# A change to a kernel

A Trainium2 kernel in Tile. Each change is traced through the code before it is run; then its result is given, and at the end why.

## The kernel

This version passes the check below.

~~~python
import math
from contextlib import ExitStack
from functools import partial
import concourse.bass as bass
import concourse.tile as tile
from concourse import mybir
from concourse.bass import ds, ts
from concourse.masks import make_identity
from concourse._compat import with_exitstack
F32 = mybir.dt.float32
U8 = mybir.dt.uint8
AF = mybir.ActivationFunctionType
ALU = mybir.AluOpType
P = 128
HEADS = 32
LN_EPS = 1e-5
MASKED = 3.0e38
NO_SCORE = 1.0e38
@with_exitstack
def xattn_kernel(
    ctx: ExitStack,
    tc: tile.TileContext,
    x: bass.AP,
    kv: bass.AP,
    mask: bass.AP,
    wq_: bass.AP,
    woT: bass.AP,
    gamma: bass.AP,
    beta: bass.AP,
    out: bass.AP,
):
    nc = tc.nc
    B, S, D = x.shape
    T = mask.shape[2]
    HD = D // HEADS
    NC = D // P
    NQ = NC
    NH = P // HD
    NS = S // P
    NT = T // P
    NO = D // 512
    K = 32
    NA = P // K
    NI = T // (2 * K)
    assert NH == 4 and NS == 2 and NT == 2 and S == 256 and T == 256 and NA == 4
    NEG_SCALE = -1.0 / math.sqrt(HD)
    N = B * NQ
    const = ctx.enter_context(tc.tile_pool(name="const", bufs=1))
    xp = ctx.enter_context(tc.tile_pool(name="xp", bufs=2))
    rp = ctx.enter_context(tc.tile_pool(name="rp", bufs=4))
    lnp = ctx.enter_context(tc.tile_pool(name="lnp", bufs=2))
    kp = ctx.enter_context(tc.tile_pool(name="kp", bufs=2))
    vp = ctx.enter_context(tc.tile_pool(name="vp", bufs=2))
    atp = ctx.enter_context(tc.tile_pool(name="atp", bufs=3))
    ep = ctx.enter_context(tc.tile_pool(name="ep", bufs=4))
    ptp = ctx.enter_context(tc.tile_pool(name="ptp", bufs=3))
    asp = ctx.enter_context(tc.tile_pool(name="asp", bufs=2))
    up = ctx.enter_context(tc.tile_pool(name="up", bufs=1))
    sm = ctx.enter_context(tc.tile_pool(name="sm", bufs=8))
    dram = ctx.enter_context(tc.tile_pool(name="dram", bufs=1, space=bass.MemoryType.DRAM))
    PS = bass.MemoryType.PSUM
    ps_s = ctx.enter_context(tc.tile_pool(name="ps_s", bufs=4, space=PS))
    ps_v = ctx.enter_context(tc.tile_pool(name="ps_v", bufs=2, space=PS))
    ps_q = ctx.enter_context(tc.tile_pool(name="ps_q", bufs=1, space=PS))
    ps_o = ctx.enter_context(tc.tile_pool(name="ps_o", bufs=1, space=PS))
    NK = D // P // 2
    ring = const.tile([P, NK, NK, P], F32, tag="ring", name="ring")
    ident = ring[:, 0, 0, :]
    make_identity(nc, ident)
    mhalf = const.tile([P, NS], F32, tag="mhalf", name="mhalf")
    nc.gpsimd.memset(mhalf, -0.5)
    ctx.enter_context(tc.manual_schedule())
    busy = ps_s.tile([P, P], F32, tag="sc", name="busy")
    for _ in range(29):
        nc.tensor.transpose(busy, ident, ident)
    xs, ks, vs, rs = {}, {}, {}, {}
    def load_x(b, s, h=None):
        if b not in xs:
            xs[b] = xp.tile([P, NS, D], F32, tag="x", name=f"x_{b}")
        cols = ds(0, D) if h is None else ts(h, 512)
        nc.sync.dma_start(xs[b][:, s, cols], x[b, ts(s, P), cols])
    def load_k(n):
        b, g = divmod(n, NQ)
        ks[n] = kp.tile([P, 2, T], F32, tag="k", name=f"k_{n}")
        nc.sync.dma_start(
            ks[n], kv[b, g // 2, :, : 2 * T].rearrange("p (g t) -> p g t", g=2)
        )
    def load_v(n):
        b, g = divmod(n, NQ)
        vs[n] = vp.tile([P, NI, P], F32, tag="v", name=f"v_{n}")
        nc.sync.dma_start(
            vs[n],
            kv[b, g // 2, :, ds(2 * T + n % 2 * NI * P, NI * P)].rearrange("p (i v) -> p i v", i=NI),
        )
    def load_res(b, s, h):
        rs[b, s, h] = rp.tile([P, 512], F32, tag="r", name=f"r_{b}_{s}_{h}")
        nc.sync.dma_start(rs[b, s, h], x[b, ts(s, P), ts(h, 512)])
    gam = const.tile([P, NC], F32, tag="gam", name="gam")
    bet = const.tile([P, NC], F32, tag="bet", name="bet")
    gs = const.tile([P, NC], F32, tag="gs", name="gs")
    qa = const.tile([P, NQ, S + 1], F32, tag="qa", name="qa")
    wq = const.tile([P, NC, NC, P], F32, tag="wq", name="wq")
    sums_x = const.tile([P, 2, NK, NA, K], F32, tag="sx", name="sx")
    kept = {
        name: dram.tile([P, NK, NK * P], F32, tag=name, name=f"kept_{name}")
        for name in ("T1", "T3")
    }
    w_t4 = const.tile([P, NK, NK, P], F32, tag="t4", name="t4")
    wo = const.tile([P, 7, NK, 512], F32, tag="wo", name="wo")
    B11, B21, B22, T1, T2, T3, T4 = range(7)
    B12 = T1
    def load_wq(o):
        nc.sync.dma_start(wq[:, o], wq_[o])
    def load_wo(which, pair):
        k, h = {B11: (0, 0), B21: (1, 0), B12: (0, 1), B22: (1, 1)}[which]
        rows = woT[ds((NK * k + 2 * pair) * P, 2 * P), ts(h, 512)]
        nc.sync.dma_start(
            wo[:, which, ts(pair, 2)], rows.rearrange("(c p) q -> p c q", c=2)
        )
    def sum_wo(which, c):
        a, b, op = {
            T3: (B22, B12, ALU.subtract), T2: (T3, B11, ALU.add),
            T4: (B21, T2, ALU.subtract), T1: (B12, B11, ALU.subtract),
        }[which]
        nc.gpsimd.tensor_tensor(wo[:, which, c], wo[:, a, c], wo[:, b, c], op)
    mks = {}
    def load_mask(b):
        mk = sm.tile([P, 2, T], U8, tag="mk", name=f"mk_{b}", bufs=1)
        nc.sync.dma_start(mk, mask[:, b : b + 2].to_broadcast([P, 2, T]))
        mks[b], mks[b + 1] = mk[:, 0], mk[:, 1]
    nc.scalar.dma_start(gam, gamma)
    nc.scalar.dma_start(bet, beta)
    for s in range(NS):
        for h in range(2):
            load_x(0, s, h)
    load_wq(0)
    load_k(0)
    load_mask(0)
    load_x(1, 0)
    load_wq(1)
    load_x(1, 1)
    for o in range(2, 5):
        load_wq(o)
    load_k(2)
    load_v(0)
    load_v(1)
    for o in range(5, 8):
        load_wq(o)
    for which, pair in ((B12, 0), (B22, 0), (B11, 0), (B12, 1), (B22, 1), (B11, 1)):
        load_wo(which, pair)
    xnTs, mvs, rstds = {}, {}, {}
    sts = {}
    def ln_stats(b, s, parts=range(3), later=None):
        if s == 0 and 0 in parts:
            mvs[b] = sm.tile([P, NS, 2], F32, tag="mv", name=f"mv_{b}", bufs=2)
            rstds[b] = sm.tile([P, NS], F32, tag="rstd", name=f"rstd_{b}", bufs=2)
        if 0 in parts:
            sts[b, s] = sm.tile([P, 2, 6], F32, tag="st", name=f"st_{b}_{s}", bufs=2)
        for h in range(2):
            if h in parts:
                nc.vector.bn_stats(sts[b, s][:, h, :], xs[b][:, s, ts(h, 512)])
        if 2 not in parts:
            return
        nc.vector.bn_aggr(mvs[b][:, s, :], sts[b, s].rearrange("p h k -> p (h k)"))
        ve = sm.tile([P, 1], F32, tag="ve", name=f"ve_{b}_{s}", bufs=2)
        nc.vector.tensor_scalar(ve, mvs[b][:, s, 1:2], LN_EPS, None, ALU.add)
        def pow_():
            nc.gpsimd.tensor_tensor(rstds[b][:, s : s + 1], ve, mhalf[:, :1], ALU.pow)
        if later is None:
            pow_()
        else:
            later.append(pow_)
    def ln_norm(b, s, engine):
        if engine is nc.scalar:
            shift = sm.tile([P, 1], F32, tag="shift", name=f"shift_{b}_{s}", bufs=2)
            nc.gpsimd.tensor_scalar(
                shift, mvs[b][:, s, 0:1], rstds[b][:, s : s + 1], -1.0, ALU.mult, ALU.mult
            )
            engine.activation(
                xs[b][:, s, :], xs[b][:, s, :], AF.Identity,
                bias=shift, scale=rstds[b][:, s : s + 1],
            )
            return
        engine.tensor_scalar(
            xs[b][:, s, :], xs[b][:, s, :], mvs[b][:, s, 0:1], rstds[b][:, s : s + 1],
            ALU.subtract, ALU.mult,
        )
    xnT0 = lnp.tile([P, NC, S + 1], F32, tag="xnT", name="xnT_0")
    xnTs[0] = lambda c: xnT0[:, c, :]
    px0 = {}
    def transpose_x0(s):
        for g in range(2):
            px0[s, g] = ps_v.tile([P, NC // 2, P], F32, tag="pv", name=f"px0_{s}_{g}")
            for i in range(NC // 2):
                nc.tensor.transpose(
                    px0[s, g][:, i, :], xs[0][:, s, ts(NC // 2 * g + i, P)], ident
                )
    def copy_x0(s, c, engine):
        to, pt = xnT0[:, c, ts(s, P)], px0[s, c // (NC // 2)][:, c % (NC // 2), :]
        g, b = gam[:, c : c + 1], bet[:, c : c + 1]
        if engine is nc.scalar:
            nc.scalar.activation(to, pt, AF.Identity, bias=b, scale=g)
        else:
            nc.vector.tensor_scalar(to, pt, g, b, ALU.mult, ALU.add)
    def first_q(s, chunks=range(NC)):
        if s == 0:
            pqs[0] = ps_q.tile([P, 512], F32, tag="pq", name="pq_0")
        cols = ds(0, P) if s == 0 else ds(P, P + 1)
        for c in chunks:
            nc.tensor.matmul(
                pqs[0][:, cols], wq[:, 0, c, :], xnT0[:, c, cols],
                start=(c == chunks[0]), stop=(c == chunks[-1]),
            )
        nc.scalar.activation(qa[:, 0, cols], pqs[0][:, cols], AF.Copy, scale=NEG_SCALE)
    xes, px1 = {}, {}
    def transpose_x1(p):
        if p == 0:
            tile_ = lnp.tile([P, NC * (S + 1)], F32, tag="xnT", name="xnT_1")
            px1["to"] = tile_[:, : NC * S].rearrange("p (c t) -> p c t", c=NC)
            xnTs[1] = lambda c: px1["to"][:, c, :]
        pt = px1[p] = ps_v.tile([P, 2, S], F32, tag="pv", name=f"px1_{p}")
        for i in range(2):
            for s in range(NS):
                nc.tensor.transpose(pt[:, i, ts(s, P)], xs[1][:, s, ts(2 * p + i, P)], ident)
    def copy_x1(p):
        nc.scalar.copy(px1["to"][:, ts(p, 2), :], px1.pop(p))
    def blocks_x(b, s):
        if s == 0:
            xes[b] = xp.tile([P, NA, NC, NS, K], F32, tag="x", name=f"xe_{b}")
        nc.vector.transpose(
            xes[b][:, :, :, s, :],
            xs[b][:, s, :].rearrange("p (c q k) -> p q c k", c=NC, q=NA),
        )
    def move_x(b, part):
        if 0 in part:
            tile_ = lnp.tile([P, NC * (S + 1)], F32, tag="xnT", name=f"xnT_{b}")
            xnT = tile_[:, : NC * S].rearrange(
                "p (a c s k) -> p a c s k", a=NA, c=NC, s=NS
            )
            to_move[b] = xnT
            xnTs[b] = lambda c: xnT[:, :, c, :, :]
        for i in part:
            a, q = i % NA, (i + i // NA) % NA
            nc.sync.dma_start(to_move[b][ts(q, K), a], xes[b][ts(a, K), q])
    to_move, pqs = {}, {}
    def make_q(n, second=False, chunks=range(NC)):
        b, o = divmod(n, NQ)
        if chunks[0] == 0:
            if second:
                bank = ps_o.tile([P, 512], F32, tag="po", name=f"pq_{n}")
            else:
                bank = ps_q.tile([P, 512], F32, tag="pq", name=f"pq_{n}")
            pqs[n] = bank[:, : S + 1] if b == 0 else bank[:, :S]
        for c in chunks:
            nc.tensor.matmul(
                pqs[n], wq[:, o, c, :], xnTs[b](c), start=(c == 0), stop=(c == NC - 1),
            )
    def copy_q(n):
        b, o = divmod(n, NQ)
        if b == 0:
            nc.scalar.activation(qa[:, o], pqs.pop(n), AF.Copy, scale=NEG_SCALE)
        elif b == 1:
            nc.scalar.activation(
                qa[:, o, :S], pqs.pop(n), AF.Identity, bias=qa[:, o, S : S + 1],
            )
        else:
            nc.scalar.activation(
                qa[:, o, :S].rearrange("p (s a k) -> p a s k", s=NS, a=NA),
                pqs.pop(n).rearrange("p (a s k) -> p a s k", s=NS, a=NA),
                AF.Identity, bias=qa[:, o, S : S + 1],
            )
    def fold(o):
        nc.gpsimd.tensor_tensor(
            wq[:, o], wq[:, o], gs.unsqueeze(2).to_broadcast([P, NC, P]), ALU.mult
        )
    SPLIT = 3
    SOON, LATE = 0, NK
    W_AT = {"B12": (SOON, 0), "B22": (SOON, NK), "B11": (LATE, 0), "B21": (LATE, NK),
            "T2": (SOON, 0), "T3": (SOON, 0)}
    def weights(name, o):
        if name == "ring":
            return ring[:, o]
        if name == "T4":
            return w_t4[:, o]
        first, k = W_AT[name]
        return wq[:, first + o, ds(k, NK)]
    def sum_wq(to, o):
        to, a, b, op = {
            "T1": ("ring", "B12", "B11", ALU.subtract), "T3": ("T3", "B22", "B12", ALU.subtract),
            "T2": ("T2", "T3", "B11", ALU.add), "T4": ("T4", "B21", "T2", ALU.subtract),
        }[to]
        nc.gpsimd.tensor_tensor(weights(to, o), weights(a, o), weights(b, o), op)
    def keep_wq(name, half):
        pair = ts(half, 2)
        if name == "T1":
            nc.sync.dma_start(kept[name][:, pair], ring[:, pair].rearrange("p o c q -> p o (c q)"))
        else:
            first, k = W_AT[name]
            nc.sync.dma_start(
                kept[name][:, pair].rearrange("p o (c q) -> p o c q", c=NK),
                wq[:, ds(first + 2 * half, 2), ds(k, NK)],
            )
    def load_ring(name, half):
        pair = ts(half, 2)
        nc.sync.dma_start(ring[:, pair].rearrange("p o c q -> p o (c q)"), kept[name][:, pair])
    Q_PRODUCTS = (
        ("S1", "ring", True), ("S4", "B22", False), ("A11", "B11", True), ("S2", "T2", False),
        ("S3", "ring", False), ("A22", "T4", False), ("A12", "B21", True),
    )
    def x_part(b, name):
        if name in ("S1", "S3"):
            return sums_x[:, 0]
        if name == "S2":
            return sums_x[:, 1]
        s, k = {"A11": (0, 0), "A12": (0, 1), "A21": (1, 0), "A22": (1, 1), "S4": (1, 0),
                "P1": (0, 0)}[name]
        return to_move[b][:, :, ts(k, NK), s, :].rearrange("p a c k -> p c a k")
    def sum_x(b, name):
        one, two, op = {
            "S1": ("A21", "A22", ALU.add), "S2": ("S1", "A11", ALU.subtract),
            "S4": ("A12", "S2", ALU.subtract), "S3": ("A22", "S2", ALU.subtract),
        }[name]
        nc.gpsimd.tensor_tensor(x_part(b, name), x_part(b, one), x_part(b, two), op)
    def query_product(b, p):
        name, which, begins = Q_PRODUCTS[p]
        if begins:
            pqs[b] = ps_q.tile([P, NK, P], F32, tag="pq", name=f"pq_{b}_{name}")
        x_ = x_part(b, name)
        for o in range(NK):
            w = weights(which, o)
            for c in range(NK):
                nc.tensor.matmul(
                    pqs[b][:, o, :], w[:, c], x_[:, c], start=begins and o + c == 0,
                    stop=c == NK - 1, skip_group_check=True,
                )
    def copy_product(b, p):
        first, s = ((SOON, 1), (SOON, 0), (LATE, 0), (SOON, 0), (SOON, 1), (LATE, 1), (LATE, 0))[p]
        to = qa[:, first : first + NK, ts(s, P)]
        if p in (0, 1, 2, 5):
            for o in range(NK):
                nc.scalar.activation(
                    x_part(b, "P1")[:, o] if p == 2 else to[:, o],
                    pqs[b][:, o, :].rearrange("p (a k) -> p a k", a=NA) if p == 2 else pqs[b][:, o, :],
                    AF.Identity, bias=qa[:, first + o, S : S + 1],
                )
        elif p == 6:
            nc.vector.tensor_tensor(
                to.rearrange("p o (a k) -> p o a k", a=NA),
                pqs[b].rearrange("p o (a k) -> p o a k", a=NA), x_part(b, "P1"), ALU.add,
            )
        else:
            nc.vector.tensor_tensor(to, pqs[b], to, ALU.add)
    mbs, scs, pTs, pvs, ats, pos = {}, {}, {}, {}, {}, {}
    def mask_bias(b):
        mbs[b] = sm.tile([P, T], F32, tag="mb", name=f"mb_{b}", bufs=1)
        nc.vector.tensor_scalar(mbs[b], mks.pop(b), 1.0, -MASKED, ALU.subtract, ALU.mult)
    def scores(n, part=range(NS)):
        if 0 in part:
            scs[n] = [
                ps_s.tile([P, NS, T], F32, tag="sc", name=f"sc_{n}_{j}") for j in range(NH)
            ]
        for s in part:
            for j in range(NH):
                r = slice(j * HD, (j + 1) * HD)
                nc.tensor.matmul(
                    scs[n][j][:, s, :], qa[r, n % NQ, ts(s, P)], ks[n - n % 2][r, n % 2, :],
                    start=True, stop=True,
                )
    def softmax(*args):
        for _ in softmax_parts(*args):
            pass
    tails = []
    def softmax_parts(n, copies=(), ahead=(), between=(), hooks={}, fill=()):
        fill = list(fill)
        def fill_in():
            if fill:
                fill.pop(0)()
        pss = scs[n]
        pT = pTs[n] = ptp.tile([P, 2, NI, NH, NS, K], F32, tag="pT", name=f"pT_{n}")
        pc = asp.tile([P, NI, NH, NS, K], F32, tag="pc", name=f"pc_{n}")
        es, mns, dens = {}, {}, {}
        def exps(j, part=range(NS)):
            if 0 in part:
                es[j] = ep.tile([P, NS, T], F32, tag="e", name=f"e_{n}_{j}")
                mns[j] = sm.tile([P, NS], F32, tag="mn", name=f"mn_{n}_{j}")
                dens[j] = sm.tile([P, NS], F32, tag="den", name=f"den_{n}_{j}")
            e, mn, den = es[j], mns[j], dens[j]
            for s in part:
                nc.vector.tensor_tensor_reduce(
                    out=e[:, s, :], in0=pss[j][:, s, :], in1=mbs[n // NQ], scale=1.0,
                    scalar=NO_SCORE, op0=ALU.add, op1=ALU.min, accum_out=mn[:, s : s + 1],
                )
                nc.scalar.activation(
                    e[:, s, :], e[:, s, :], AF.Exp, bias=mn[:, s : s + 1], scale=-1.0,
                    accum_out=den[:, s : s + 1],
                )
        def normalize(j):
            rden = sm.tile([P, NS], F32, tag="rden", name=f"rden_{n}_{j}")
            nc.vector.reciprocal(rden, dens[j])
            for s in range(NS):
                nc.gpsimd.tensor_scalar(
                    es[j][:, s, :], es[j][:, s, :], rden[:, s : s + 1], 1.0,
                    ALU.mult, ALU.mult,
                )
        def blocks(j):
            nc.vector.transpose(
                pT[:, :, :, j, :, :].rearrange("p a i s k -> p (a i) s k"),
                es[j].rearrange("p s (b t) -> p b s t", t=K),
            )
        def aside(j):
            nc.scalar.copy(pc[:, :, ts(j, 2)], pT[:, 1, :, ts(j, 2)])
        if n == 0:
            for j in range(NH - 1):
                exps(j, (0,))
            yield
            exps(NH - 1, (0,))
            fill_in()
            yield
            for j in range(NH):
                exps(j, (1,))
            normalize(0)
            fill_in()
        else:
            exps(0)
            while tails:
                tails.pop()()
            late = "p1" in hooks
            if not late:
                for done in list(pvs):
                    copy_at(done)
            exps(1)
            for hook in hooks.get("soon", ()):
                hook()
            exps(2)
            normalize(0)
            for hook in hooks.get("p1", ()):
                hook()
            exps(3)
            if late:
                for done in list(pvs):
                    copy_at(done)
        if n <= NQ:
            for copy in copies:
                copy()
        for hook in hooks.get(0, ()):
            hook()
        normalize(1)
        fill_in()
        blocks(0)
        for hook in hooks.get(1, ()):
            hook()
        normalize(2)
        fill_in()
        blocks(1)
        aside(0)
        normalize(3)
        fill_in()
        blocks(2)
        while fill:
            fill_in()
        if n > NQ:
            for copy in copies:
                copy()
        def tail():
            blocks(3)
            aside(1)
            for r in range(2):
                nc.sync.dma_start(pT[ts(2 * r, K), 1], pT[ts(2 * r + 1, K), 0])
            for load in between:
                load()
            for r in range(2):
                nc.sync.dma_start(pT[ts(2 * r + 1, K), 0], pc[ts(2 * r, K)])
        for load in ahead:
            load()
        if n < NQ or N - NQ < n < N - 1:
            tails.append(tail)
        else:
            tail()
        yield
    def values(n):
        pvs[n] = [
            ps_v.tile([P, 2, NS, K], F32, tag="pv", name=f"pv_{n}_{r}") for r in range(2)
        ]
        pT = pTs.pop(n)
        for i in range(NI):
            for j in range(NH):
                for r in range(2):
                    nc.tensor.matmul(
                        pvs[n][r][j * HD : (j + 1) * HD],
                        vs[n][ts(r, 2 * K), i, ts(j, HD)],
                        pT[ts(r, 2 * K), :, i, j, :, :],
                        start=(i == 0), stop=(i == NI - 1),
                    )
    def copy_at(n):
        b, c = divmod(n, NQ)
        k, c = divmod(c, NK)
        if c == 0:
            ats[b, k] = atp.tile([P, NK, NS, NA, K], F32, tag="at", name=f"at_{b}_{k}")
        for r, pv in enumerate(pvs.pop(n)):
            nc.scalar.copy(
                ats[b, k][:, c, :, ts(r, 2), :], pv.rearrange("p a s k -> p s a k")
            )
    PRODUCTS = (
        ("A11", B11, True), ("A12", B21, False), ("S2", T2, True), ("S3", T3, False),
        ("A22", T4, False), ("S1", T1, True), ("S4", B22, False),
    )
    P1_ASIDE = (0, 2, 3, 4, 5)
    STEPS = ((0, 0, 0), (4, 0, 3), (0, 1, 2), (0, 2, 2), (0, 2, 1), (0, 1, 2), (0, 0, 3), (0, 1, 2),
             (0, 2, 0))
    ENDS = ((0, 0, 2), (0, 0, 5), (0, 0, 5)) + ((0, 0, 4),) * 4 + ((0, 0, 0),)
    ENDS_TO = {2: (0, 0), 3: (0, 1), 4: (1, 1), 5: (1, 0), 6: (1, 1), 7: (0, 1)}
    def steps_of(b):
        if b == B - 2:
            return ENDS
        if b == 0:
            return STEPS[:1] + ((0, 6, 0), (0, 2, 0), (0, 4, 1), (0, 3, 1)) + STEPS[5:]
        return STEPS[:1] + ((0, 7, 0),) + STEPS[2:] if b in P1_ASIDE else STEPS
    assert all(sum(map(sum, steps_of(b))) == len(PRODUCTS) * NK for b in range(B - 1))
    def operand(b, name):
        if name in ("S2", "S1"):
            return s2s[b]
        s, k = {"A11": (0, 0), "A12": (0, 1), "A21": (1, 0), "A22": (1, 1),
                "S3": (1, 0), "S4": (0, 1)}[name]
        return ats[b, k][:, :, s].rearrange("p c a k -> p c (a k)")
    def sum_at(b, name, c=slice(0, NK)):
        if name == "S2" and c.start == 0:
            s2s[b] = up.tile([P, NK, P], F32, tag="s2", name=f"s2_{b}")
        one, two, op = {
            "S3": ("A11", "A21", ALU.subtract), "S2": ("A22", "S3", ALU.subtract),
            "S1": ("S2", "A11", ALU.add), "S4": ("A12", "S2", ALU.subtract),
        }[name]
        nc.gpsimd.tensor_tensor(
            operand(b, name)[:, c], operand(b, one)[:, c], operand(b, two)[:, c], op
        )
    s2s, p1s, p1_pos = {}, {}, {}
    def product_steps(b, steps):
        for step in steps:
            p, c = divmod(step, NK)
            name, which, begins = PRODUCTS[p]
            begins = begins or b in P1_ASIDE and name == "A12"
            po = pos.get(b)
            if b == B - 2 and name in ("A12", "S2"):
                begins = name == "A12"
                if begins and c == 0:
                    po_q[0] = ps_q.tile([P, 512], F32, tag="pq", name=f"po_{b}_{name}")
                po = po_q[0] if begins else po
            elif b in P1_ASIDE and name == "A11":
                if c == 0:
                    p1_pos[b] = ps_q.tile([P, 512], F32, tag="pq", name=f"po_{b}_{name}")
                po = p1_pos[b]
            elif begins and c == 0:
                po = pos[b] = ps_o.tile([P, 512], F32, tag="po", name=f"po_{b}_{name}")
            nc.tensor.matmul(
                po, operand(b, name)[:, c], wo[:, which, c],
                start=begins and c == 0, stop=c == NK - 1,
                skip_group_check=not begins,
            )
    def keep_p1(b):
        p1s[b] = up.tile([P, 512], F32, tag="p1", name=f"p1_{b}")
        nc.scalar.copy(p1s[b], p1_pos.get(b) or pos[b])
    po_q, ends_kept = [None], {}
    def copy_po(b, i):
        if "tile" not in ends_kept:
            tile_ = lnp.tile([P, NC * (S + 1)], F32, tag="xnT", name="ends")
            ends_kept["tile"] = tile_[:, : 4 * 512].rearrange("p (i q) -> p i q", i=4)
        ends_kept[i] = ends_kept["tile"][:, i % 4]
        nc.scalar.copy(ends_kept[i], pos[b])
    def take_po_q(b):
        nc.vector.tensor_tensor(p1s[b], po_q[0], p1s[b], ALU.add)
        ends_kept[2] = p1s[b]
    def add_kept(b, i, s, h):
        r = rs[b, s, h]
        nc.gpsimd.tensor_tensor(r, r, ends_kept[i], ALU.add)
    def send(b, s, h):
        nc.sync.dma_start(out[b, ts(s, P), ts(h, 512)], rs.pop((b, s, h)))
    def add_p1(b, s, h):
        r = rs[b, s, h]
        nc.gpsimd.tensor_tensor(r, r, p1s[b], ALU.add)
    def take(b, s, h):
        r = rs[b, s, h]
        nc.vector.tensor_tensor(r, pos[b], r, ALU.add)
    def store(b, s, h, po=None):
        r = rs.pop((b, s, h))
        nc.vector.tensor_tensor(r, pos[b] if po is None else po, r, ALU.add)
        nc.sync.dma_start(out[b, ts(s, P), ts(h, 512)], r)
    end_sums = {"S1": ring[:, 0], "S2": ring[:, 1], "S4": ring[:, 2]}
    end_p1 = ring[:, 3].rearrange("p c q -> p (c q)")
    def end_operand(name):
        return end_sums[name] if name in end_sums else operand(B - 1, name)
    def end_sum(chunks, engine):
        for name, one, two, op in (
            ("S2", "A22", "S3", ALU.subtract), ("S1", "S2", "A11", ALU.add),
            ("S4", "A12", "S2", ALU.subtract),
        ):
            engine.tensor_tensor(
                end_operand(name)[:, chunks], end_operand(one)[:, chunks],
                end_operand(two)[:, chunks], op,
            )
    def end_steps(po, name, which, chunks, begins=(), cols=slice(0, 512)):
        for c in chunks:
            nc.tensor.matmul(
                po, end_operand(name)[:, c], wo[:, which, c, cols],
                start=c in begins, stop=True, skip_group_check=True,
            )
    def end_add(r, po):
        nc.vector.tensor_tensor(r, po, r, ALU.add)
    START = 3
    new_qs, halves, made = [], {}, START
    for n in range(N):
        k = 0 if n == NQ + 1 else min(1, NQ * SPLIT - made)
        if 1 <= n <= NQ and n % 2 == 0:
            made += 1
        new_qs.append(range(made, made + k))
        made += k
        if 1 <= n <= NQ:
            halves[n] = made if n % 2 else made - 2
    firsts = {NQ * (b - 1) + 2: b for b in range(SPLIT, B)}
    products = {n + p: (b, p) for n, b in firsts.items() for p in range(len(Q_PRODUCTS))}
    assert not any(n in products and new_qs[n] for n in range(N))
    loads, stats, norms, trans, moves, biases, masks = (
        {n: [] for n in range(N)} for _ in range(7)
    )
    for b in range(1, B):
        first = NQ * (b - 1) + 2
        if b == 1:
            when = dict(moves=())
        elif b == 2:
            when = dict(
                loads=(0, 1), stats=(2, 3), norms=(3, 3), trans=(4, 5),
                moves=tuple(5 + (i + 2) // 6 for i in range(16)),
            )
        else:
            when = dict(
                loads=(first - 12, first - 11) if b == SPLIT else (first - 13, first - 12),
                stats=(first - 10, first - 9) if b == SPLIT else (first - 11, first - 9),
                norms=(first - 8, first - 7), trans=(first - 7, first - 6),
                moves=tuple(first - 6 + (i + 2) // 6 for i in range(16)),
            )
        for table, key in (
            (loads, "loads"), (stats, "stats"), (norms, "norms"), (trans, "trans"),
        ):
            for i, n in enumerate(when.get(key, ())):
                assert n < first
                table[n].append((b, i))
        for n in range(N):
            part = [i for i, slot in enumerate(when["moves"]) if slot == n]
            if part:
                assert n < first - 1
                moves[n].append((b, part))
        biases[NQ * b - 2].append(b)
        if b % 2 == 0:
            masks[NQ * b - 7].append(b)
    sums = {n: [] for n in range(N)}
    for n, which, *chunks in (
        (3, T3, 0), (4, T3, 1), (5, T2, 0), (6, T2, 1), (7, T3, 2), (8, T3, 3), (8, T2, 2),
        (9, T2, 3), (10, T4, 0), (11, T4, 1, 2), (12, T4, 3), (12, T1, 0), (13, T1, 1, 2),
        (14, T1, 3),
    ):
        sums[n] += [partial(sum_wo, which, c) for c in chunks]
    for n, which, *chunks in (
        (9, "T1", 0), (14, "T1", 1, 2), (15, "T1", 3), (15, "T3", 0), (16, "T3", 1),
        (17, "T3", 2), (18, "T3", 3), (19, "T2", 0), (20, "T2", 1, 2, 3), (21, "T4", 0, 1), (22, "T4", 2, 3),
    ):
        sums[n] += [partial(sum_wq, which, o) for o in chunks]
    S3_SLOTS = [(b, NQ * b + {0: NQ, 1: NQ - 1}.get(b, NQ - 2)) for b in range(B)]
    away, rings = {n: [] for n in range(N)}, {n: [] for n in range(N)}
    for n, name, half in (
        (15, "T1", 0), (16, "T1", 1), (17, "T3", 0), (19, "T3", 1),
    ):
        away[n].append(partial(keep_wq, name, half))
    for n, b in firsts.items():
        for slots, name in (
            ((n - 3, n - 2), "T1"), ((n, n + 2 if b == SPLIT else n + 1), "T3"),
        ):
            if b > SPLIT or name != "T1":
                for half, slot in enumerate(slots):
                    rings[slot].append(partial(load_ring, name, half))
    ln_stats(0, 0)
    ln_stats(0, 1, (0,))
    ln_norm(0, 0, nc.vector)
    ln_stats(0, 1, (1, 2))
    transpose_x0(0)
    early, late = (0, 1, 2, 3, 6, 7), (4, 5)
    for c in early + late:
        copy_x0(0, c, nc.vector if c > 5 else nc.scalar)
    nc.gpsimd.tensor_copy(xnT0[:, :, S], bet)
    ln_norm(0, 1, nc.vector)
    first_q(0, early + late)
    mask_bias(0)
    transpose_x0(1)
    scores(0, (0,))
    for c in range(NC):
        copy_x0(1, c, nc.scalar if c < NC // 2 else nc.vector)
    first = softmax_parts(0, (partial(copy_q, 1), partial(copy_q, 2)), (), (), {}, [
        partial(ln_stats, 1, 0), partial(ln_stats, 1, 1),
        partial(ln_norm, 1, 0, nc.vector),
    ])
    next(first)
    first_q(1)
    make_q(1, second=True, chunks=range(2))
    next(first)
    scores(0, (1,))
    make_q(1, second=True, chunks=range(2, NC))
    make_q(2)
    for _ in first:
        pass
    ln_norm(1, 1, nc.gpsimd)
    steps, evacuations = {}, {n: [] for n in range(N + 1)}
    for b in range(B - 1):
        done, ends = 0, b == B - 2
        for i, counts in enumerate(steps_of(b)):
            n = NQ * (b + 1) + i
            for place, k in enumerate(counts):
                steps.setdefault((n, place), []).append((b, range(done, done + k)))
                done += k
        for i, *what in (
            ((2, keep_p1), (3, take_po_q), *((i, copy_po, i) for i in range(3, 8))) if ends else
            ((1, keep_p1), *(((2, add_p1, 0, 0),) if b in P1_ASIDE else ()), (2, store, 0, 0), (3, take, 0, 1), (4, take, 1, 1), (6, store, 1, 0),
             (7, store, 1, 1), (8, store, 0, 1))
        ):
            evacuations[NQ * (b + 1) + i].append((what[0], b, *what[1:]))
    def project_steps(n, place):
        for one in steps.get((n, place), ()):
            product_steps(*one)
    EARLY_V = range(NQ, N - NQ + 1)
    for n in range(N):
        b, i = divmod(n - NQ, NQ)
        new_q = new_qs[n]
        between = []
        if n % 2 == 0 and n + 4 < N:
            between.append(partial(load_k, n + 4))
        ahead = [partial(load_v, n)] if n > 1 and n not in EARLY_V else []
        between += rings[n]
        if b >= 0:
            if b == B - 2 and i - 1 in (5, 6):
                between.append(partial(send, b, *ENDS_TO[i - 1]))
            if i < 4:
                between.append(partial(load_res, b, *((0, 0), (0, 1), (1, 1), (1, 0))[i]))
        if n < NQ - 2:
            between += [partial(load_x, *args) for args in loads[n]]
        between += [partial(load_mask, one) for one in masks[n]]
        if n in (3, 4):
            between.append(partial(load_wo, B21, n - 3))
        if n == N - 4:
            again = xp.tile([P, NS, D], F32, tag="x", name="x_again")
            for s in range(NS):
                between.append(partial(nc.sync.dma_start, again[:, s, :], x[B - 1, ts(s, P), :]))
        if n + 1 < N:
            scores(n + 1)
        project_steps(n, 0)
        hooks, now, behind = {}, [], []
        for what, one, *args in evacuations[n]:
            if one == B - 2:
                now.append(partial(what, one, *args))
            else:
                place = 0 if i in (3, 4, 6) or i < 3 and what is not add_p1 else "soon" if i == 2 else 1
                if one not in P1_ASIDE and i in (1, 2):
                    place = "p1" if what is keep_p1 else "soon"
                hooks.setdefault(place, []).append(partial(what, one, *args))
        if n >= 2:
            values(n - 2)
        project_steps(n, 1)
        copies = [partial(copy_q, q) for q in new_q]
        if n in halves and n % 2 == 0:
            make_q(halves[n], second=True, chunks=range(NC // 2, NC))
            copies.insert(0, partial(copy_q, halves[n]))
        for q in new_q:
            make_q(q)
        if n in products:
            query_product(*products[n])
            copies.append(partial(copy_product, *products[n]))
        for one in now:
            one()
        fill = []
        if n < 2:
            transpose_x1(2 * n)
            transpose_x1(2 * n + 1)
            fill = [partial(copy_x1, 2 * n), partial(copy_x1, 2 * n + 1)]
        elif n <= NQ:
            fill = [partial(ln_stats, *args, parts=(i,)) for args in stats[n] for i in range(3)]
            fill += [partial(blocks_x, *args) for args in trans[n]]
        if n + 1 < N:
            softmax(n + 1, copies, ahead, between, hooks, fill)
        else:
            copy_at(n - 2)
            for load in ahead + between:
                load()
        if b >= 0 and i == 1:
            sum_at(b, "S2", *((slice(NK - 1, NK),) if b == B - 2 else ()))
        later = []
        if n > NQ:
            for args in stats[n]:
                ln_stats(*args, later=later)
        for args in norms[n]:
            ln_norm(*args, nc.scalar)
        if n > NQ:
            for args in trans[n]:
                blocks_x(*args)
        if n + 1 in EARLY_V:
            load_v(n + 1)
        for args in moves[n]:
            move_x(*args)
        if n >= NQ - 2:
            for args in loads[n]:
                load_x(*args)
        for one in away[n]:
            one()
        for one in biases[n]:
            mask_bias(one)
        project_steps(n, 2)
        for one, slot in S3_SLOTS:
            if n == slot:
                sum_at(one, "S3")
        if b >= 0:
            for name in {2: ("S4",), 3 if b == B - 2 else 5: ("S1",)}.get(i, ()):
                sum_at(b, name)
            if i == 0 and b == B - 2:
                sum_at(b, "S2", slice(0, NK - 1))
        for slot, name in ((n + 2, "S1"), (n + 2, "S2"), (n + 1, "S4"), (n - 1, "S3")):
            if slot in firsts:
                sum_x(firsts[slot], name)
        if b == B - 2:
            if i > 2:
                add_kept(b, i, *ENDS_TO[i])
        elif b >= 0 and i in (3, 4, 5):
            add_p1(b, *{3: (0, 1), 4: (1, 1), 5: (1, 0)}[i])
        for one in later:
            one()
        if n in halves and n % 2:
            make_q(halves[n], second=True, chunks=range(NC // 2))
        if n == 0:
            nc.gpsimd.tensor_scalar(gs, gam, NEG_SCALE, 1.0, ALU.mult, ALU.mult)
        if n < NQ:
            fold(n)
        for one in sums[n]:
            one()
        if N - NQ + 2 < n < N - 1:
            c = n - (N - NQ + 3)
            if c == 0:
                last = ps_q.tile([P, 512], F32, tag="pq", name="po_last")
            end_steps(last, "A11", B11, (c,), (0,))
    send(B - 2, *ENDS_TO[7])
    add_kept(B - 2, 2, *ENDS_TO[2])
    send(B - 2, *ENDS_TO[2])
    r00, r01, r10, r11 = (again[:, s, ts(h, 512)] for s in range(NS) for h in range(2))
    def end_store(s, h, cols=slice(0, 512)):
        nc.sync.dma_start(
            out[B - 1, ts(s, P), ds(512 * h + cols.start, cols.stop - cols.start)],
            again[:, s, ds(512 * h + cols.start, cols.stop - cols.start)],
        )
    nc.scalar.copy(end_p1, last)
    end_sum(slice(0, 2), nc.gpsimd)
    nc.gpsimd.tensor_tensor(r00, r00, end_p1, ALU.add)
    nc.gpsimd.tensor_tensor(r01, r01, end_p1, ALU.add)
    to_c11, to_c21, to_c22, to_c12 = (
        ps_s.tile([P, 512], F32, tag="sc", name=f"po_end_{i}") for i in range(4)
    )
    for c in range(2):
        end_steps(to_c11, "A12", B21, (c,), (0,))
        end_steps(to_c21, "A22", T4, (c,), (0,))
    values(N - 2)
    copy_at(N - 2)
    end_sum(slice(2, 3), nc.gpsimd)
    end_steps(last, "S3", T3, range(NK))
    end_add(r10, last)
    end_add(r11, last)
    s2t2 = ps_o.tile([P, 512], F32, tag="po", name="po_end_s2")
    end_steps(s2t2, "S2", T2, range(2), (0,))
    values(N - 1)
    copy_at(N - 1)
    end_sum(slice(3, 4), nc.vector)
    first_cols, last_cols = slice(0, 384), slice(384, 512)
    end_steps(to_c22, "S1", T1, range(2), (0,))
    end_steps(s2t2, "S2", T2, (2,))
    for r in (r01, r10, r11):
        end_add(r, s2t2)
    end_steps(to_c22, "S1", T1, (2,))
    end_steps(to_c11, "A12", B21, (2,))
    end_steps(to_c21, "A22", T4, (2,))
    end_steps(to_c22, "S2", T2, (3,))
    end_steps(to_c22, "S1", T1, (3,))
    end_add(r11, to_c22)
    end_store(1, 1)
    end_add(r01, to_c22)
    end_steps(to_c21, "A22", T4, (3,))
    end_steps(to_c21, "S2", T2, (3,))
    end_add(r10, to_c21)
    end_store(1, 0)
    end_steps(to_c11, "A12", B21, (3,))
    end_add(r00, to_c11)
    end_store(0, 0)
    for cols in (first_cols, last_cols):
        po = to_c12[:, cols] if cols.start == 0 else ps_v.tile([P, P], F32, tag="pv", name="po_end")
        end_steps(po, "S4", B22, range(NK), (0,), cols)
        end_add(r01[:, cols], po)
        end_store(0, 1, cols)
def kernel(x, ctx_4096, mask_BxS2_bf1, L0_xattn_Wq, L0_xattn_Wout, L0_xattn_ln_gamma, L0_xattn_ln_beta):
    import numpy as np
    import concourse.bacc as bacc
    from concourse.bass_utils import run_bass_kernel_spmd
    x = np.ascontiguousarray(x)
    v = np.ascontiguousarray(ctx_4096)
    B, T, D = v.shape
    order = np.arange(T).reshape(T // 64, 2, 32).transpose(1, 0, 2).reshape(T)
    keys = v.transpose(0, 2, 1)[:, :, order].reshape(B, D // 256, 2, P, T)
    keys = keys.transpose(0, 1, 3, 2, 4).reshape(B, D // 256, P, 2 * T)
    values = v.reshape(B, T // 64, 64, D // 256, 2, P).transpose(0, 3, 2, 4, 1, 5)
    values = np.tile(values.reshape(B, D // 256, 64, 4 * T), (1, 1, 2, 1))
    arrays = {
        "x": x,
        "kv": np.concatenate([keys, values], axis=3),
        "mask": np.ascontiguousarray(np.asarray(mask_BxS2_bf1)[:, order]).view(np.uint8)[None],
        "wq": np.ascontiguousarray(
            np.asarray(L0_xattn_Wq).reshape(D // P, P, D // P, P).transpose(0, 3, 2, 1)
        ),
        "woT": np.ascontiguousarray(np.asarray(L0_xattn_Wout).T),
        "gamma": np.ascontiguousarray(np.asarray(L0_xattn_ln_gamma).reshape(-1, P).T),
        "beta": np.ascontiguousarray(np.asarray(L0_xattn_ln_beta).reshape(-1, P).T),
    }
    arrays = {f"in_{n}_dram": a for n, a in arrays.items()}
    nc = bacc.Bacc(
        "TRN2", target_bir_lowering=False, num_devices=1, dynamic_dma_scratch_size=1024
    )
    args = [
        nc.dram_tensor(n, a.shape, mybir.dt.from_np(a.dtype), kind="ExternalInput").ap()
        for n, a in arrays.items()
    ]
    args.append(nc.dram_tensor("out_0_dram", x.shape, F32, kind="ExternalOutput").ap())
    with tile.TileContext(nc) as tc:
        xattn_kernel(tc, *args)
    r = run_bass_kernel_spmd(nc, [arrays], core_ids=[0])
    return r.results[0]["out_0_dram"]
~~~

## The check

Each version is built for the chip and then run in the instruction-level simulator with its race detector on. The run must end, and the outputs must be finite and agree with the reference within bounds. A version can fail by a data race, a semaphore race, a deadlock, NaN or inf, wrong values, a read of memory that it has not written, or a refusal by the build. The simulator fills memory that was never written with NaN and refuses most reads of bytes that still belong to an earlier tile. Tile gives a tile its slot at its first write; tiles of one tag take their slots in the order in which the code first writes them, while other ready work may be reordered; a deadlock over slots is found when the kernel is built.

## Change 1, to the kernel above

~~~diff
--- before.py
+++ after.py
@@ -477,8 +477,14 @@
         else:
             tail()
         yield
-    def values(n):
-        pvs[n] = [
+    def values_pair(n):
+        both = [
+            ps_v.tile([P, 2, 2, NS, K], F32, tag="pv", name=f"pv_{n}_{r}") for r in range(2)
+        ]
+        for i in range(2):
+            values(n + i, [tile_[:, i] for tile_ in both])
+    def values(n, to=None):
+        pvs[n] = to or [
             ps_v.tile([P, 2, NS, K], F32, tag="pv", name=f"pv_{n}_{r}") for r in range(2)
         ]
         pT = pTs.pop(n)
@@ -723,6 +729,7 @@
         for one in steps.get((n, place), ()):
             product_steps(*one)
     EARLY_V = range(NQ, N - NQ + 1)
+    PAIRS = [n for n in range(NQ + 3, N - NQ, 2) if n % NQ != 1]
     for n in range(N):
         b, i = divmod(n - NQ, NQ)
         new_q = new_qs[n]
@@ -757,7 +764,9 @@
                 if one not in P1_ASIDE and i in (1, 2):
                     place = "p1" if what is keep_p1 else "soon"
                 hooks.setdefault(place, []).append(partial(what, one, *args))
-        if n >= 2:
+        if n in PAIRS:
+            values_pair(n - 2)
+        elif n >= 2 and n - 1 not in PAIRS:
             values(n - 2)
         project_steps(n, 1)
         copies = [partial(copy_q, q) for q in new_q]
~~~

### Trace

1. The diff, hunk by hunk.
 - Hunk 1: new `values_pair(n)` allocates two `ps_v` tiles `[P, 2, 2, NS, K]` (tag `pv`) and calls `values` twice on `tile_[:, i]`. `values` gains `to=None`.
 - Hunk 2: `PAIRS = [n for n in range(NQ + 3, N - NQ, 2) if n % NQ != 1]`.
 - Hunk 3: the loop calls `values_pair(n - 2)` in PAIRS, skips the turn after it, and otherwise calls `values(n - 2)`. This moves reads of `pTs` and `vs`, the population of `pvs`, and through `copy_at` the first writes of the `at` tiles.

2. Coverage of values. NQ = 8, so PAIRS is 11, 13, 15, 19, 21, 23, 27, and so on. n=10 does values(8), 11 does 9 and 10, 12 nothing, 13 does 11 and 12, 14 nothing, 15 does 13 and 14, 16 nothing, 17 does 15, 18 does 16 (17 is not in PAIRS), 19 does 17 and 18. The last pair lies below N-8 and the turn after it is skipped likewise. Each chunk is computed exactly once.

3. Are the operands of the early chunk ready? At n=13, values(12) needs `pTs[12]`, made by `softmax(12)` in turn 11. Its tail ran at once, since 12 is neither below NQ nor above N-NQ. `vs[12]` was loaded in turn 11 by `load_v(n + 1)`. Both writers precede the read.

4. Slots of `pT` (3) and `v` (2). Turn 13 frees pT 11 and 12 before `softmax(14)` writes pT_14, and turn 14 writes pT_15 into the slot of 12, already freed. `load_v(13)` in turn 12 wants the slot of v_11, whose reader comes in turn 13 on TensorE, just as before the change. The sync queue waits there, but the DMAs of pT_11 and pT_12 were queued earlier, so nothing loops back. These slots close.

5. PSUM size and bits. A pair tile is 2·2·2·32·4 = 1024 bytes a partition, inside one 2 KiB bank, and the tag already has 2 KiB tiles. Does `start=(i == 0)` of the second chunk clear bits that the first needs? In `values`, all i up to `stop=(i == NI - 1)` are issued for chunk n before chunk n+1 begins. The Trainium skill's PSUM page says `first_mm` clears bits over bank × quadrant, not data. The first chunk's groups are complete, so its sums stay. Row tile r keeps its own bank r for both chunks, so two row tiles never share a bank.

6. Shapes. `tile_[:, i]` is `[P, 2, NS, K]`. The slice `[j * HD : (j + 1) * HD]` and the rearrange `"p a s k -> p s a k"` in `copy_at` fit it. `to or [...]` sees a nonempty list. The operands are legal.

7. Evacuation. `for done in list(pvs): copy_at(done)` in `softmax(n + 1)` now runs for both chunks in one turn. So `copy_at` of an even chunk m in a pair moves from turn m+2 to turn m+1. Where m is a multiple of 4, `if c == 0: ats[b, k] = atp.tile(...)` opens a new `at` tile one turn earlier. Multiples of 8 are kept out of pairs by `n % NQ != 1`: chunk 16 stays at turn 18. Multiples such as 12, 20 and 28 are moved: chunk 12 goes from turn 14 to turn 13.

8. Is a slot of `at` free at turn 13? `atp` has bufs=3. First writes come in the order (0,0), (0,1), (1,0), (1,1). The tile (1,1) needs the slot of (0,0), so every accessor of `ats[0, 0]` must be finished.
 - A11, A12, S2 and S3 steps of b=0: with counts 0, 6, 2, 5, 4 in turns 8 to 12, 17 steps are emitted by turn 12, so steps 12 to 15 (S3, operand (0,0)) are before turn 13.
 - S2 was summed in turn 9 and S4 in turn 10.
 - S1 is `"S1": ("S2", "A11", ALU.add)`. It reads A11 = `ats[0, 0]`, and is emitted by `{2: ("S4",), 3 if b == B - 2 else 5: ("S1",)}` at i=5, which is turn 13, after the `softmax(14)` call.
 SPLIT = 3 is below B, so b=0 is not B-2 and the 5 applies.

9. Previously `copy_at(12)` came in turn 14, after that sum. Now it comes in turn 13, inside `softmax(14)`, before the sum. Does this merely stall, or does it close a cycle? `evacuations` has no entry for i=5 with b=0 (its entries are 1, 2, 3, 4, 6, 7, 8), so `late` is false and the copies are emitted between `exps(0)` and `exps(1)`.
 - ScalarE order in turn 13: Exp of j=0, copies of chunk 11, first copy of chunk 12 (waits for the slot of `ats[0, 0]`), then Exp of j=1 with `accum_out=den`.
 - GpSimd order: `normalize(0)`, `normalize(1)`, `normalize(2)`, `normalize(3)`, then `sum_at(0, "S1")`.
 - `normalize(1)` multiplies by `rden`, the reciprocal of `dens[1]`, which the Exp of j=1 on ScalarE writes.
 So the copy waits for the S1 sum, the S1 sum stands behind `normalize(1)`, and that waits for an Exp standing behind the copy.

10. Can the order on an engine break the cycle? The kernel enters `tc.manual_schedule()` before this code, which suggests that each engine keeps the order written. The Trainium skill's PSUM page gives the ScalarE and GpSimd queues as strict FIFO, so no reordering happens on the chip. A builder that hoists the ready S1 sum above `normalize(1)` would escape. What `manual_schedule` permits is not printed, which leaves a small doubt. Data readiness does not help: S1's inputs are ready, but its place in the queue is behind a blocked instruction.

11. Does the same hold later? At n=21, chunk 20 opens (2,1), needing the slot of (1,0), while S1 of b=1 comes at i=5 of turn 21. The pattern repeats for each batch with b < B-2. The first occurrence is n=13.

12. Weighing. Coverage, operands, bank bits and shapes hold. The `at` tile opened one turn early waits on a sum queued behind work that itself waits for the copy. With written engine order this is certain, and a cycle over slots is found at the build. The forecast is a deadlock at `copy_at(12)` in turn 13, with the remaining chance resting on reordering by the scheduler.

Verdict before the run: it deadlocks (chance of passing: 10 in 100).

### Result

The version deadlocked.

~~~text
DeadlockException: Deadlock detected!
Tile at_1_1_2122 (needed by I-2123, InstTensorCopy from kernel.py::506) is waiting for a slot of tag 'at' of pool 'atp' (bufs=3); all of that tag's slots are held by at_0_0_633, at_0_1_1161, at_1_0_1695.
Tile pq_20_2201 (needed by I-2202, InstMatmult from kernel.py::255) is waiting for a slot of tag 'pq' of pool 'ps_q' (bufs=1); all of that tag's slots are held by pq_19_2102.
If the tiles on a line above must be live at the same time, raise bufs= for their tag or give some of them another tag.
  line 938, in kernel: with tile.TileContext(nc) as tc:
~~~

## Trying a fix

Steps 8 and 9 of the trace hold this fault: `at_1_1_2122` is chunk 12's tile, and `at_0_0_633` is held for the S1 sum. The repair can put that sum ahead of the copy. S1 can move to `i == 4`; dropping the pair would lose part of the change. The wait of `pq_20_2201` likely follows.

~~~diff
--- before.py
+++ after.py
@@ -822,5 +822,5 @@
                 sum_at(one, "S3")
         if b >= 0:
-            for name in {2: ("S4",), 3 if b == B - 2 else 5: ("S1",)}.get(i, ()):
+            for name in {2: ("S4",), 3 if b == B - 2 else 4: ("S1",)}.get(i, ()):
                 sum_at(b, name)
             if i == 0 and b == B - 2:
~~~

By the end of turn `i == 3` the S2 product has all its steps, 8 to 11, and S4 was summed at `i == 2`, so S1 may overwrite `s2s` at `i == 4`. S3's last step, 15, also comes in that turn. Every use of the old `at` tile then precedes the copy at `i == 5`, in every batch with such a pair. The risk is a second fault in the shared PSUM tiles that the deadlock hid. Chance of passing: 88 in 100.

The patched version passed the check.

The run confirms that the build finds no waiting loop and that no second fault in the shared PSUM tiles shows in the simulator; the patched version was not run on a chip. The patch cures the fault for the check and keeps every pair. It gives up one turn of slack: the S1 sum now stands ahead of the next turn's normalizing on GpSimd. That `pq_20` was a knock-on fits the pass.

## Why change 1 failed

The rule that decides the case comes from the code and the message: a tile can take a slot only once every use of the tile holding it is finished, so with each engine kept in written order none of those uses may stand behind work that waits for the new tile's first write. Before the change, `copy_at(12)` came in turn 14, after the S1 sum, and that order protected these lines.

On a chip. The build stops while the instructions are being ordered, so no program exists and nothing reaches a chip.

The trace in hindsight. The forecast was right. Steps 8 and 9 decided it, and both hold. Step 10 left open what `manual_schedule` permits; the result settles that the builder did not hoist the S1 sum past the blocked instruction. Step 8 took `SPLIT` to be below B, and B is not printed; that b=0 is not B-2 follows without it, because turn 13 is in `PAIRS` only if 13 is below `N - NQ`, which needs B of at least 3. Step 11's later cycles were not run separately, but the patched version moves the sum in those batches too, and it passed. The trace did not foresee the `pq_20` line.

To carry over. When a change evacuates a chunk a turn earlier, find whether that chunk opens a new tile, and check that every use of the tile whose slot it takes is written earlier, or at least does not wait, through data or through its place in a queue, for the evacuation or for work queued behind it.
